# A change to a kernel

A Trainium2 kernel in Tile for eight cores. Each change is traced through the code before it is run; then its result is given, and at the end why.

## The inputs

From the reference program:

~~~python
kernel_name = 'mk_hybrid_d1_jaxref_r8_9d45ff'
~~~

The reference program's inputs, by name, type and shape, before any split over the cores:

~~~text
L0_attn_a_x: bfloat16 [8, 256, 128]
L0_attn_a_norm_scale: bfloat16 [128]
L0_attn_a_in_w: bfloat16 [128, 512]
L0_attn_a_in_b: bfloat16 [512]
L0_attn_a_conv_w: bfloat16 [4, 256]
L0_attn_a_conv_b: bfloat16 [256]
L0_attn_a_xproj_w: bfloat16 [256, 96]
L0_attn_a_dt_w: bfloat16 [64, 256]
L0_attn_a_dt_b: bfloat16 [256]
L0_attn_a_A_log: bfloat16 [256, 16]
L0_attn_a_D: bfloat16 [256]
L0_attn_a_out_w: bfloat16 [256, 128]
L0_attn_a_out_b: bfloat16 [128]
L0_attn_b_W_uv: bfloat16 [128, 640]
L0_attn_b_b_uv: bfloat16 [640]
L0_attn_b_gamma: bfloat16 [2, 128]
L0_attn_b_beta: bfloat16 [2, 128]
L0_attn_b_W_out: bfloat16 [256, 128]
L0_attn_b_b_out: bfloat16 [128]
L0_ffn_router_w: bfloat16 [128, 8]
L0_ffn_w_gate: bfloat16 [8, 128, 352]
L0_ffn_w_up: bfloat16 [8, 128, 352]
L0_ffn_w_down: bfloat16 [8, 352, 128]
~~~

## The kernel

This version passes the check below. Parts that the changes do not touch are left out, as marked.

~~~python
import concourse.bass as bass
import concourse.tile as tile
from concourse import mybir
F32 = mybir.dt.float32
BF = mybir.dt.bfloat16
ACT = mybir.ActivationFunctionType
ALU = mybir.AluOpType
P = 128
T = 256
H = 128
I = 256
N = 16
R = 64
K = 4
E = 8
INTER = 352
NT = E * INTER // P
SILU_SET = "silu_and_others"
EXP_SET = "natural_log_exp_and_others"
def input_shard_spec():
    return {"L0_attn_a_x": (("core_a", "core_b", "hbm"), None, None)}
def mixed_tiles():
    res = []
    for e in range(1, E):
        if (e * INTER) % P:
            res.append(((e * INTER) // P, e, (e * INTER) % P))
    return res
PE, AE, DVE, POOL, HW = "PE", "ACT", "DVE", "POOL", "HW"
class Root:
    def __init__(self, shape, tile=None, bank=False):
        self.shape, self.tile, self.is_bank = list(shape), tile, bank
        self.hist, self.last_mm, self.users, self.slot = [], None, [], None
class Lazy:
    def __init__(self, root, chain=(), box=None):
        self.root, self.chain, self.box = root, chain, box
    def __getitem__(self, idx):
        box = self.box
        if box is None:
            tup = idx if isinstance(idx, tuple) else (idx,)
            box = []
            for k, n in enumerate(self.root.shape):
                s = tup[k] if k < len(tup) else slice(None)
                box.append(s.indices(n)[:2] if isinstance(s, slice) else (s, s + 1))
        return Lazy(self.root, self.chain + ((None, idx, None),), box)
    def _call(self, name, *a, **kw):
        return Lazy(self.root, self.chain + ((name, a, kw),), self.box)
    def rearrange(self, *a, **kw):
        return self._call("rearrange", *a, **kw)
    def unsqueeze(self, *a):
        return self._call("unsqueeze", *a)
    def broadcast_to(self, *a):
        return self._call("broadcast_to", *a)
    def real(self, tile=None):
        o = self.root.tile if tile is None else tile
        for name, a, kw in self.chain:
            o = o[a] if name is None else getattr(o, name)(*a, **kw)
        return o
class Op:
    __slots__ = ("i", "eng", "fn", "kw", "dur", "lat", "preds", "succs", "banks", "first", "start", "xfer", "prio", "tag")
class EngineProxy:
    def __init__(self, plan, eng, real):
        self._plan, self._eng, self._real = plan, eng, real
    def __getattr__(self, name):
        def record(*args, **kw):
            for key, a in zip(("out", "value"), args):
                kw[key] = a
            return self._plan.add(self._eng, name, getattr(self._real, name), kw)
        return record
def overlap(a, b):
    return all(x[0] < y[1] and y[0] < x[1] for x, y in zip(a, b))
def covers(a, b):
    return all(x[0] <= y[0] and y[1] <= x[1] for x, y in zip(a, b))
class Plan:
    LAT = {PE: 190, AE: 150, DVE: 140, POOL: 130}
    SELF = {PE: 0, AE: 140, DVE: 125, POOL: 60}
    CAP = {"A": 3, "B": 2, "ACC": 3, "T": 3}
    def __init__(self, nc, banks):
        self.nc, self.banks, self.ops = nc, banks, []
        self.table = Root([1])
        self.vector = EngineProxy(self, DVE, nc.vector)
        self.gpsimd = EngineProxy(self, POOL, nc.gpsimd)
        self.scalar = EngineProxy(self, AE, nc.scalar)
        self.tensor = EngineProxy(self, PE, nc.tensor)
        self.sync = EngineProxy(self, HW, nc.sync)
    def bank(self, cls):
        r = Root([128, 512], bank=True)
        r.cls = cls
        return Lazy(r)
    def add(self, eng, name, fn, kw):
        op = Op()
        op.i, op.eng, op.fn, op.kw, op.tag = len(self.ops), eng, fn, kw, name
        op.preds, op.succs, op.banks, op.first, op.xfer, op.start = {}, [], [], None, 0, None
        reads, writes = [], []
        for k, v in kw.items():
            if isinstance(v, Lazy):
                (writes if k == "out" else reads).append(v)
        if name == "preload_act_table_set":
            writes.append(Lazy(self.table)[:])
        elif name == "activation" and kw["func"].name not in ("Copy", "Identity", "Relu", "Square"):
            reads.append(Lazy(self.table)[:])
        if name == "dma_start":
            op.eng = POOL if eng == POOL else HW
        self.estimate(op, name, kw)
        for v in reads:
            for o, box, w in v.root.hist:
                if w and overlap(box, v.box):
                    self.edge(o, op)
        for v in writes:
            for o, box, w in v.root.hist:
                if overlap(box, v.box):
                    self.edge(o, op)
            if eng == PE:
                if v.root.last_mm is not None:
                    self.edge(v.root.last_mm, op)
                v.root.last_mm = op
        for v in reads:
            v.root.hist.append((op, v.box, False))
        for v in writes:
            v.root.hist = [h for h in v.root.hist if h[0] is op or not covers(v.box, h[1])]
            v.root.hist.append((op, v.box, True))
        for v in reads + writes:
            r = v.root
            if r.is_bank and r not in op.banks:
                op.banks.append(r)
                if not r.users:
                    op.first = r
                r.users.append(op)
        self.ops.append(op)
        return op
    def edge(self, a, b):
        if a is not b:
            b.preds[a] = True
    def latency(self, a, b):
        if a.tag == "dma_start":
            return a.lat
        return self.SELF[a.eng] if a.eng == b.eng else self.LAT[a.eng]
    def shape(self, v):
        return v.real(self.banks[0] if v.root.is_bank else None)
    def estimate(self, op, name, kw):
        eng = op.eng
        op.lat = 0
        lazies = {k: v for k, v in kw.items() if isinstance(v, Lazy)}
        key = "in_" if name in ("bn_stats", "max") else "out"
        n = 1
        if key in lazies:
            for d in list(self.shape(lazies[key]).shape)[1:]:
                n *= d
        wide = any(v.root.is_bank or self.shape(v).dtype == mybir.dt.float32
                   for k, v in lazies.items() if not k.startswith("scalar"))
        psum = any(v.root.is_bank for v in lazies.values())
        ptr = sum(1 for k in ("scalar1", "scalar2", "scalar", "scale", "bias") if isinstance(kw.get(k), Lazy))
        if name == "dma_start":
            op.dur = 510 if eng == POOL else 377
            ap = self.shape(kw["out"])
            per = n * 2
            op.xfer = per * ap.shape[0] / 340 * (1.9 if ap.shape[-1] < 256 else 1.0)
            op.lat = 1550 + op.xfer
        elif eng == PE:
            f32 = self.shape(kw["lhsT"]).dtype == mybir.dt.float32
            op.dur = 4 * n * 0.45 + 230 if f32 else max(18, n * 0.47 + 3)
        elif name == "preload_act_table_set":
            op.dur = 1283
        elif eng == AE:
            op.dur = (51 if psum else 93) + n / 1.2 + 40 * ptr
        elif eng == DVE:
            rate = {"tensor_tensor": 1.04 if wide else 0.52, "scalar_tensor_tensor": 1.04,
                    "tensor_tensor_scan": 2.08, "memset": 0.6, "bn_stats": 1.04, "max": 0.5}.get(
                        name, 1.04 if psum else 0.52 if wide else 0.26)
            op.dur = 66 + n * rate + 60 * ptr
        else:
            pw = kw.get("op") == ALU.pow
            op.dur = 505 if pw else 125 + 0.89 * n if name == "affine_select" else 30 + 0.84 * n if name == "memset" else \
                110 + 0.8 * n + 60 * ptr
    def schedule(self, begin):
        ops = self.ops
        for o in ops:
            o.succs = []
        for o in ops:
            for p in o.preds:
                p.succs.append(o)
        for o in reversed(ops):
            o.prio = o.dur + max((self.latency(o, s) + s.prio for s in o.succs), default=0)
        best = None
        for _ in range(6):
            end, order = self.forward(begin)
            if end is not None and (best is None or end < best[0]):
                best = (end, order, {o: o.start for o in ops}, {r: r.slot for r in self.roots()})
            if end is None:
                break
            self.backward()
        self.length = best[0]
        for o in ops:
            o.start = best[2][o]
        for r, s in best[3].items():
            r.slot = s
        return best[1]
    def roots(self):
        seen = {}
        for o in self.ops:
            for r in o.banks:
                seen[r] = True
        return list(seen)
    def forward(self, begin):
        free = dict(begin)
        left = {o: len(o.preds) for o in self.ops}
        ready = {o: 0 for o in self.ops}
        cand = {e: [] for e in free}
        for o in self.ops:
            if not left[o]:
                cand[o.eng].append(o)
        slots = [0] * len(self.banks)
        used = {c: 0 for c in self.CAP}
        remaining = {r: len(r.users) for r in self.roots()}
        owner = [None] * len(self.banks)
        order, dma_free, end = [], 0, 0
        while len(order) < len(self.ops):
            pick = None
            for e, cs in cand.items():
                if not cs:
                    continue
                if e == HW:
                    o = min(cs, key=lambda o: o.i)
                    t = max(free[e], ready[o])
                    key = (t, 0, o.i)
                    if pick is None or key < pick[0]:
                        pick = (key, o, t)
                    continue
                avail = [slots[k] for k in range(len(slots)) if owner[k] is None]
                opts = []
                for o in cs:
                    r = ready[o]
                    if o.first is not None:
                        if not avail or used[o.first.cls] >= self.CAP[o.first.cls]:
                            continue
                        r = max(r, min(avail))
                    opts.append((max(free[e], r), o))
                if not opts:
                    continue
                t0 = min(t for t, _ in opts)
                t, o = max(((t, o) for t, o in opts if t <= t0 + 60), key=lambda x: (x[1].prio - (x[0] - t0), -x[1].i))
                key = (t, -o.prio, o.i)
                if pick is None or key < pick[0]:
                    pick = (key, o, t)
            if pick is None:
                return None, None
            _, o, t = pick
            o.start = t
            free[o.eng] = t + o.dur
            end = max(end, t + o.dur)
            cand[o.eng].remove(o)
            order.append(o)
            if o.first is not None:
                k = min((k for k in range(len(slots)) if owner[k] is None), key=lambda k: slots[k])
                owner[k], o.first.slot = o.first, k
                used[o.first.cls] += 1
            for r in o.banks:
                remaining[r] -= 1
                slots[r.slot] = max(slots[r.slot], t + o.dur + 120)
                if not remaining[r]:
                    owner[r.slot] = None
                    used[r.cls] -= 1
            extra = 0
            if o.tag == "dma_start":
                dma_free = max(dma_free, t + o.dur + 650) + o.xfer
                extra = dma_free + 900
            for s in o.succs:
                left[s] -= 1
                ready[s] = max(ready[s], extra or t + o.dur + self.latency(o, s))
                if not left[s]:
                    cand[s.eng].append(s)
        return end, order
    def backward(self):
        fin = {o: o.start + o.dur for o in self.ops}
        left = {o: len(o.succs) for o in self.ops}
        ready = {o: 0 for o in self.ops}
        free, cand = {}, {}
        for o in self.ops:
            free.setdefault(o.eng, 0)
            cand.setdefault(o.eng, [])
            if not left[o]:
                cand[o.eng].append(o)
        done, res = 0, {}
        while done < len(self.ops):
            pick = None
            for e, cs in cand.items():
                if not cs:
                    continue
                t0 = max(free[e], min(ready[o] for o in cs))
                o = max((o for o in cs if ready[o] <= t0), key=lambda o: (fin[o], o.i))
                if pick is None or t0 < pick[0]:
                    pick = (t0, o)
            t, o = pick
            cand[o.eng].remove(o)
            free[o.eng] = t + o.dur
            res[o] = t + o.dur
            done += 1
            for p in o.preds:
                left[p] -= 1
                ready[p] = max(ready[p], t + o.dur + self.latency(p, o))
                if not left[p]:
                    cand[p.eng].append(p)
        for o in self.ops:
            o.prio = res[o]
    def issue(self, begin, fill):
        order = self.schedule(begin)
        busy = [[] for _ in self.banks]
        for r in self.roots():
            busy[r.slot].append((min(o.start for o in r.users), max(o.start + o.dur for o in r.users) + 150))
        pe_end = begin[PE]
        for o in order:
            if o.eng == PE:
                if o.start - pe_end > 250:
                    for k, bank in enumerate(self.banks):
                        if all(b <= pe_end or a >= o.start for a, b in busy[k]):
                            fill(bank, int((o.start - pe_end) * 0.6 / 107))
                            break
                pe_end = o.start + o.dur
            kw = {k: (v.real(self.banks[v.root.slot] if v.root.is_bank else None) if isinstance(v, Lazy) else v)
                  for k, v in o.kw.items()}
            args = [kw.pop(k) for k in ("out", "value") if k in kw] if o.tag in ("matmul", "memset", "preload_act_table_set") else []
            o.fn(*args, **kw)
class Moe:
    def __init__(self, net, tag, src, dtype):
        self.net, self.tag, self.src = net, tag, src
        self.res = net.t([P, H], dtype, "res_" + tag)
        self.dW = net.t([P, E, P], BF, "dW_" + tag[-1])
        self.xs = net.t([P, E, P], BF, "xs_" + tag[-1])
        self.hd = net.t([P, NT, P], BF, "hid_" + tag[-1])
        self.sg = net.t([P, NT, P], BF, "sg_" + tag[-1])
        self.po, self.pu = None, {}
    def norm(self):
        net, nc, tag = self.net, self.net.nc, self.tag
        self.mv, self.rs = net.stats(self.src[:], tag)
        self.xc = net.t([P, H], F32, "xc_" + tag)
        nc.vector.tensor_scalar(out=self.xc[:], in0=self.src[:], scalar1=self.mv[:, 0:1], scalar2=None, op0=ALU.subtract)
    def evac(self, eng, out, in_):
        if eng is self.net.nc.scalar:
            self.net.act(out, in_, ACT.Copy)
        else:
            eng.tensor_copy(out=out, in_=in_)
    def route(self, eng):
        net = self.net
        xcT = net.t([P, P], F32, "xcT_" + self.tag)
        pt = net.bank("T")
        net.mm(pt[:, :P], self.xc[:], net.identf[:], True, True)
        self.evac(eng, xcT[:], pt[:, :P])
        self.pr = net.bank("ACC")
        net.mm(self.pr[:, :E], xcT[:], net.routerf[:], True, True)
    def scale(self):
        net = self.net
        self.xn = net.t([P, H], BF, "xn_" + self.tag)
        net.nc.vector.tensor_scalar(out=self.xn[:], in0=self.xc[:], scalar1=self.rs[:], scalar2=None, op0=ALU.mult)
    def transpose(self, eng):
        net = self.net
        self.xT = net.t([P, P], BF, "xT_" + self.tag)
        pt = net.bank("T")
        net.mm(pt[:, :P], self.xn[:], net.ident[:], True, True)
        self.evac(eng, self.xT[:], pt[:, :P])
    def top2(self):
        net, nc, tag, pr = self.net, self.net.nc, self.tag, self.pr
        top = net.t([P, 8], F32, "top" + tag)
        nmid = net.t([P, 1], F32, "nmid" + tag)
        self.d = net.t([P, E], F32, "d" + tag)
        self.sel = net.t([P, E], F32, "sel" + tag)
        nc.vector.max(out=top[:], in_=pr[:, :E])
        nc.vector.tensor_scalar(out=nmid[:], in0=top[:, 0:1], scalar1=top[:, 1:2], scalar2=0.5, op0=ALU.add, op1=ALU.mult)
        nc.vector.tensor_scalar(out=self.d[:], in0=pr[:, :E], scalar1=nmid[:], scalar2=None, op0=ALU.subtract)
        nc.vector.tensor_scalar(out=self.sel[:], in0=pr[:, :E], scalar1=top[:, 1:2], scalar2=0.5, op0=ALU.is_ge, op1=ALU.mult)
        net.act(self.d[:], self.d[:], ACT.Tanh, scale=self.rs[:])
    def weights(self):
        net = self.net
        self.we = net.t([P, E], F32, "we" + self.tag)
        net.nc.vector.scalar_tensor_tensor(out=self.we[:], in0=self.d[:], scalar=1.0, in1=self.sel[:], op0=ALU.add, op1=ALU.mult)
    def spread(self):
        for e in range(0, E, 4):
            self.net.diag(self.dW[:, e : e + 4], self.we[:, e : e + 4], 4)
    def experts(self, k):
        net, es = self.net, slice(4 * k, 4 * k + 4)
        pxs = net.bank("T")
        net.mm(pxs[:], self.xn[:], self.dW[:, es].rearrange("p e t -> p (e t)"), True, True)
        net.act(self.xs[:, es].rearrange("p e t -> p (e t)"), pxs[:], ACT.Copy)
    def gate(self, k):
        net, w = self.net, min(4, NT - 4 * k)
        wgf = net.wg[:].rearrange("p e i -> p (e i)")
        pg = net.bank("A")
        for q in range(w):
            net.mm(pg[:, q * P : (q + 1) * P], wgf[:, (4 * k + q) * P : (4 * k + q + 1) * P], self.xT[:], True, True)
        net.act(self.sg[:, 4 * k : 4 * k + w].rearrange("p g t -> p (g t)"), pg[:, : w * P], ACT.Silu)
    def up(self, k):
        net, w = self.net, min(4, NT - 4 * k)
        wuf = net.wu[:].rearrange("p e i -> p (e i)")
        pu = self.pu[k] = net.bank("B")
        for q in range(w):
            gg = 4 * k + q
            o = pu[:, q * P : (q + 1) * P]
            if gg in net.mixed:
                e, _, z = net.mixed[gg]
                net.mm(o, net.wuz[:, z, 0], self.xs[:, e - 1], True, False)
                net.mm(o, net.wuz[:, z, 1], self.xs[:, e], False, True)
            else:
                net.mm(o, wuf[:, gg * P : (gg + 1) * P], self.xs[:, gg * P // INTER], True, True)
    def hid(self, k):
        w = min(4, NT - 4 * k)
        gs = slice(4 * k, 4 * k + w)
        self.net.nc.vector.tensor_tensor(out=self.hd[:, gs].rearrange("p g t -> p (g t)"), in0=self.pu.pop(k)[:, : w * P],
                                         in1=self.sg[:, gs].rearrange("p g t -> p (g t)"), op=ALU.mult)
    def down(self, k):
        net = self.net
        if k == 0:
            self.po = net.bank("ACC")
        for g in range(4 * k, min(4 * k + 4, NT)):
            net.mm(self.po[:, :H], self.hd[:, g], net.wd[:, g], g == 0, g == NT - 1)
    def finish(self):
        self.net.nc.vector.tensor_tensor(out=self.res[:], in0=self.po[:, :H], in1=self.src[:], op=ALU.add)
class Gau:
    def __init__(self, net, s, src):
        self.net, self.s, self.src = net, s, src
        self.tag, self.ts = f"g{s}", slice(s * P, (s + 1) * P)
    def norm(self):
        self.mv, self.rs = self.net.stats(self.src[:], self.tag)
    def scale(self):
        net = self.net
        self.xn = net.t([P, H], BF, "xn_" + self.tag)
        net.nc.vector.tensor_scalar(out=self.xn[:], in0=self.src[:], scalar1=self.mv[:, 0:1], scalar2=self.rs[:],
                                    op0=ALU.subtract, op1=ALU.mult)
    transpose, evac = Moe.transpose, Moe.evac
    def qk(self):
        net, nc, g = self.net, self.net.nc, self.net.gbf
        base = net.t([P, P], BF, "base" + self.tag)
        pb = net.bank("T")
        net.mm(pb[:, :P], net.wuv[:, 512:640], self.xT[:], True, False)
        net.mm(pb[:, :P], net.buv[:, 512:640], net.ones[:, :P], False, True)
        net.act(base[:], pb[:, :P], ACT.Silu)
        nc.vector.tensor_scalar(out=net.kT[:, self.ts], in0=base[:], scalar1=g[:, 1:2], scalar2=g[:, 3:4], op0=ALU.mult, op1=ALU.add)
        nc.vector.tensor_scalar(out=net.qT[:, self.ts], in0=base[:], scalar1=g[:, 0:1], scalar2=g[:, 2:3], op0=ALU.mult, op1=ALU.add)
    def vu(self):
        net = self.net
        pv = net.bank("T")
        net.mm(pv[:, :256], self.xT[:], net.wuv[:, 256:512], True, False)
        net.mm(pv[:, :256], net.ones[:, :P], net.buv[:, 256:512], False, True)
        net.act(net.v[:, self.s], pv[:, :256], ACT.Silu)
        pu = net.bank("T")
        for c in range(2):
            cs = slice(c * P, (c + 1) * P)
            net.mm(pu[:, cs], net.wuv[:, cs], self.xT[:], True, False)
            net.mm(pu[:, cs], net.buv[:, cs], net.ones[:, :P], False, True)
        net.act(net.u[:, :, self.ts], pu[:, :T].rearrange("p (c t) -> p c t", c=2), ACT.Silu)
class Attn:
    def __init__(self, net, s, g):
        self.net, self.s, self.src, self.ts = net, s, g.src, g.ts
        self.res = net.t([P, H], F32, f"x3_{s}")
    def scores(self):
        net, nc = self.net, self.net.nc
        psc = net.bank("B")
        for j in range(2):
            net.mm(psc[:, j * P : (j + 1) * P], net.kT[:, j * P : (j + 1) * P], net.qT[:, self.ts], True, True)
        rl = net.t([P, 2 * P], BF, f"rl{self.s}")
        self.sq = net.t([P, 2, P], BF, f"sq{self.s}")
        if self.s == 0:
            nc.vector.tensor_scalar(out=rl[:], in0=psc[:, :T], scalar1=0.0, scalar2=None, op0=ALU.max)
        else:
            net.act(rl[:], psc[:, :T], ACT.Relu)
        nc.vector.tensor_tensor(out=self.sq[:].rearrange("p j n -> p (j n)"), in0=rl[:], in1=rl[:], op=ALU.mult)
    def apply(self):
        net = self.net
        pa = net.bank("A")
        for c in range(2):
            for j in range(2):
                net.mm(pa[:, c * P : (c + 1) * P], net.v[:, j, c * P : (c + 1) * P], self.sq[:, j], j == 0, j == 1)
        self.ua = net.t([P, 2, P], BF, f"ua{self.s}")
        net.nc.vector.tensor_tensor(out=self.ua[:], in0=pa[:, :T].rearrange("p (c t) -> p c t", c=2),
                                    in1=net.u[:, :, self.ts], op=ALU.mult)
    def out(self):
        net = self.net
        po = net.bank("ACC")
        net.mm(po[:, :H], self.ua[:, 0], net.w_out[:, 0], True, False)
        net.mm(po[:, :H], net.ones[:, :P], net.b_out[:], False, False)
        net.mm(po[:, :H], self.ua[:, 1], net.w_out[:, 1], False, True)
        net.nc.vector.tensor_tensor(out=self.res[:], in0=po[:, :H], in1=self.src[:], op=ALU.add)
class Net:
    def __init__(self, tc, ins, out, sb, ps):
        self.tc, self.ins, self.out, self.sb = tc, ins, out, sb
        self.nc = Plan(tc.nc, [ps.tile([P, 512], F32, name=f"bank{k}") for k in range(8)])
        self.rings = {}
    def t(self, shape, dtype, name, bufs=1):
        ring = self.rings.setdefault(name, [])
        if len(ring) < bufs:
            ring.append(Lazy(Root(shape, self.sb.tile(shape, dtype, name=f"{name}_{len(ring)}"))))
            return ring[-1]
        ring.append(ring.pop(0))
        return ring[-1]
    def bank(self, tag):
        return self.nc.bank(tag)
    def mm(self, out, lhsT, rhs, start, stop):
        return self.nc.tensor.matmul(out, lhsT=lhsT, rhs=rhs, start=start, stop=stop)
    def act(self, out, in_, func, **kw):
        return self.nc.scalar.activation(out=out, in_=in_, func=func, **kw)
    def diag(self, out, col, n):
        self.nc.gpsimd.affine_select(out=out, in_=col.unsqueeze(2).broadcast_to([P, n, P]), pattern=[[0, n], [-1, P]],
                                     base=0, channel_multiplier=1, compare_op=ALU.is_equal, fill=0.0)
    def consts(self):
        nc = self.nc
        self.mask = self.t([P, T], BF, "mask")
        nc.vector.memset(self.mask[:], 1.0)
        for k in range(1, K):
            nc.vector.memset(self.mask[: K - k, k - 1 : k], 0.0)
        self.mhalf = self.t([P, 1], F32, "mhalf")
        nc.vector.memset(self.mhalf[:], -0.5)
        self.xT = self.t([P, K - 1 + T], BF, "xT")
        nc.vector.memset(self.xT[:, : K - 1], 0.0)
        self.aall = self.t([P, 4, 4, 4, P], F32, "aall")
        nc.vector.memset(self.aall[:].rearrange("p a b c t -> p (a b c) t")[:, :, 0:1], 0.0)
    def loads(self):
        nc, i, t = self.nc, self.ins, self.t
        self.ident = self.t([P, P], BF, "ident")
        nc.gpsimd.memset(self.ident[:], 1.0)
        nc.gpsimd.affine_select(out=self.ident[:], in_=self.ident[:], pattern=[[-1, P]], base=0,
                                channel_multiplier=1, compare_op=ALU.is_equal, fill=0.0)
        sp, aq, pq = nc.sync, nc.scalar, nc.gpsimd
        row = lambda ap: ap.rearrange("(o i) -> o i", o=1)
        self.x = [t([P, H], BF, f"x{s}") for s in range(2)]
        self.in_w = t([P, 2 * I], BF, "in_w")
        self.convw_bc = t([P, K, I], BF, "convw_bc")
        self.alog = t([P, 2, N], BF, "alog")
        self.xproj = t([P, 2, R + 2 * N], BF, "xproj")
        self.dt_w = t([R + 2 * N, I], BF, "dt_w")
        self.nscale = t([P, 1], BF, "nscale")
        self.dt_b = t([P, 2], BF, "dt_b")
        self.c5 = t([P, I], BF, "c5")
        self.b5 = t([K, I], BF, "b5")
        nc.vector.memset(self.c5[:], 0.0)
        self.warm = t([P, P], BF, "warm")
        nc.vector.memset(self.warm[:], 1.0)
        self.ones = self.warm
        rows = t([P, I + H + 640 + H], BF, "rows")
        nc.vector.memset(self.dt_w[R:], 0.0)
        nc.vector.memset(rows[:], 0.0)
        self.dcol = t([P, 2], BF, "dcol")
        pq.dma_start(out=self.nscale[:], in_=i["L0_attn_a_norm_scale"][:].rearrange("(p o) -> p o", o=1))
        pq.dma_start(out=self.c5[:K], in_=i["L0_attn_a_conv_w"][:, :])
        pq.dma_start(out=self.b5[:K], in_=i["L0_attn_a_in_b"][:I].partition_broadcast(K))
        pq.dma_start(out=self.c5[K : K + 1], in_=row(i["L0_attn_a_conv_b"][:]))
# ... lines 543 to 555 left out
    def late_loads(self):
# ... lines 557 to 568 left out
        for a in range(2):
            es = slice(a * h2, (a + 1) * h2)
            sp.dma_start(out=self.wg[:, es], in_=i["L0_ffn_w_gate"][es].rearrange("e h i -> h e i"))
            sp.dma_start(out=self.wu[:, es], in_=i["L0_ffn_w_up"][es].rearrange("e h i -> h e i"))
        sp.dma_start(out=self.wd[:], in_=i["L0_ffn_w_down"][:, :, :].flatten().rearrange("(n p h) -> p n h", p=P, h=H))
        self.wuv = t([P, 640], BF, "wuv")
        sp.dma_start(out=self.wuv[:], in_=i["L0_attn_b_W_uv"][:, :])
        sp.dma_start(out=self.buv[:1], in_=row(i["L0_attn_b_b_uv"][:]))
        self.gb = t([P, 4], BF, "gb")
        sp.dma_start(out=self.gb[:, 0:2], in_=i["L0_attn_b_gamma"][:, :].rearrange("g p -> p g"), allow_slow_non_contiguous=True)
        sp.dma_start(out=self.gb[:, 2:4], in_=i["L0_attn_b_beta"][:, :].rearrange("g p -> p g"), allow_slow_non_contiguous=True)
        self.w_out = t([P, 2, H], BF, "w_out")
        sp.dma_start(out=self.w_out[:], in_=i["L0_attn_b_W_out"][:, :].rearrange("(c p) h -> p c h", p=P))
        sp.dma_start(out=self.b_out[:1], in_=row(i["L0_attn_b_b_out"][:]))
    def stats(self, src, tag, rms=False):
        nc = self.nc
        st = self.t([P, 6], F32, "st_" + tag)
        mv = self.t([P, 2], F32, "mv_" + tag)
        ve = self.t([P, 1], F32, "ve_" + tag)
        rs = self.t([P, 1], F32, "rs_" + tag)
        nc.vector.bn_stats(out=st[:], in_=src)
        nc.vector.bn_aggr(out=mv[:], in_=st[:])
        if rms:
            nc.vector.tensor_scalar(out=ve[:], in0=mv[:, 1:2], scalar1=1.0 + 1e-6, scalar2=1e-11, op0=ALU.mult, op1=ALU.add)
        else:
            nc.vector.tensor_scalar(out=ve[:], in0=mv[:, 1:2], scalar1=1e-5, scalar2=None, op0=ALU.add)
        nc.gpsimd.tensor_tensor(out=rs[:], in0=ve[:], in1=self.mhalf[:], op=ALU.pow)
        return mv, rs
    def mamba_pre(self):
        nc, t, tc = self.nc, self.t, self.tc
        ident, T3 = self.ident, (lambda ap: ap.rearrange("p (c t) -> p c t", c=2))
        nc.scalar.preload_act_table_set(EXP_SET)
        self.a_neg = t([P, 2, N], F32, "a_neg")
        self.act(self.a_neg[:], self.alog[:], ACT.Exp)
        nc.scalar.preload_act_table_set(SILU_SET)
        nsc = t([P, 1], F32, "nsc")
        wk = t([P, K, I], BF, "wk")
        xn = [t([P, H], BF, f"xn_m{s}") for s in range(2)]
        mv, rs, pt, pc = [None] * 2, [None] * 2, [None] * 2, [None] * 2
        def make_xn(s):
            nc.vector.tensor_scalar(out=xn[s][:], in0=self.x[s][:], scalar1=mv[s][:, 0:1], scalar2=rs[s][:],
                                    op0=ALU.subtract, op1=ALU.mult)
            pt[s] = self.bank("T")
            self.mm(pt[s][:, :P], xn[s][:], ident[:], True, True)
        def make_wk(c):
            cs = slice(c * P, (c + 1) * P)
            nc.vector.tensor_tensor(out=wk[:, :, cs], in0=self.in_w[:, cs].unsqueeze(1).broadcast_to([P, K, P]),
                                    in1=self.convw_bc[:, :, cs], op=ALU.mult)
        def make_xT(s):
            nc.vector.tensor_scalar(out=self.xT[:, K - 1 + s * P : K - 1 + (s + 1) * P], in0=pt[s][:, :P], scalar1=nsc[:],
                                    scalar2=None, op0=ALU.mult)
        def conv_mm(s, c):
            cs = slice(c * P, (c + 1) * P)
            for k in range(K):
                self.mm(pc[s][:, cs], wk[:, k, cs], self.xT[:, s * P + k : s * P + k + P], k == 0, False)
            self.mm(pc[s][:, cs], self.c5[:, cs], self.mask[:, s * P : (s + 1) * P], False, True)
        for s in range(2):
            mv[s], rs[s] = self.stats(self.x[s][:], f"m{s}", rms=True)
            if s == 0:
                nc.vector.tensor_copy(out=nsc[:], in_=self.nscale[:])
        nc.gpsimd.tensor_tensor(out=self.c5[:K], in0=self.c5[:K], in1=self.b5[:], op=ALU.mult)
        px = self.bank("B")
        make_xn(0)
        for c in range(2):
            self.mm(px[: R + 2 * N, c * P : (c + 1) * P], self.xproj[:, c, :], ident[:], True, True)
        make_xT(0)
        make_wk(0)
        pc[0], pc[1] = self.bank("A"), self.bank("A")
        conv_mm(0, 0)
        make_xn(1)
        make_wk(1)
        make_xT(1)
        nc.vector.tensor_scalar(out=self.a_neg[:], in0=self.a_neg[:], scalar1=-1.0, scalar2=None, op0=ALU.mult)
        dtb = t([P, 2], F32, "dtb")
        xpT = t([R + 2 * N, 2, P], BF, "xpT")
# ... lines 644 to 648 left out
        for q in range(4):
            self.diag(self.dA[:, 0, 4 * q : 4 * q + 4], self.a_neg[:, 0, 4 * q : 4 * q + 4], 4)
        pw = self.bank("ACC")
        self.act(xpT[:].rearrange("p c i -> p (c i)"), px[: R + 2 * N, :T], ACT.Copy)
        conv_mm(0, 1)
        self.act(conv[:, :, :P], T3(pc[0][:, :T]), ACT.Silu)
        conv_mm(1, 0)
        conv_mm(1, 1)
        for c in range(2):
            self.mm(pw[:, c * I : (c + 1) * I], xpT[:, c], self.dt_w[:], True, True)
        nc.vector.tensor_copy(out=dtb[:], in_=self.dt_b[:])
        nc.vector.tensor_copy(out=wz[:].rearrange("p c i -> p (c i)"), in_=pw[:])
        self.act(conv[:, :, P:], T3(pc[1][:, :T]), ACT.Silu)
        nc.scalar.preload_act_table_set(EXP_SET)
        self.bc = t([P, 2, 2 * N], F32, "bc")
# ... lines 664 to 668 left out
        def z_mm(s):
            ts = slice(s * P, (s + 1) * P)
            pz[s] = self.bank("ACC")
            for c in range(2):
                cs = slice(c * P, (c + 1) * P)
                for k in range(2):
                    self.mm(pz[s][:, cs], wz[:, k, cs], conv[:, k, ts], k == 0, k == 1)
        def bc_mm(s):
            pb[s] = self.bank("T")
            for c in range(2):
                self.mm(pb[s][:, : 2 * N], conv[:, c, s * P : (s + 1) * P], self.xproj[:, c, R:], c == 0, c == 1)
        def z_min(s, c):
            ts = slice(s * P, (s + 1) * P)
            nc.vector.tensor_scalar(out=zm[:, c, ts], in0=pz[s][:, c * P : (c + 1) * P], scalar1=dtb[:, c : c + 1], scalar2=30.0,
                                    op0=ALU.add, op1=ALU.min)
        def bc_evac(s):
            nc.vector.tensor_copy(out=self.bc[:, s], in_=pb[s][:, : 2 * N])
        def z_exp(s, cr):
            ts = slice(s * P, (s + 1) * P)
            self.act(zm[:, cr, ts], zm[:, cr, ts], ACT.Exp)
        def z_ln(s, cr):
            ts = slice(s * P, (s + 1) * P)
            self.act(zm[:, cr, ts], zm[:, cr, ts], ACT.Ln, bias=1.0)
        def z_delta(s, c):
            ts = slice(s * P, (s + 1) * P)
            nc.vector.scalar_tensor_tensor(out=self.delta[:, c, ts], in0=pz[s][:, c * P : (c + 1) * P], scalar=dtb[:, c : c + 1],
                                           in1=zm[:, c, ts], op0=ALU.add, op1=ALU.max)
            nc.vector.tensor_tensor(out=dx[:, c, ts], in0=self.delta[:, c, ts], in1=conv[:, c, ts], op=ALU.mult)
        def dx_t(s, c, pd):
            self.mm(pd[:, c * P : (c + 1) * P], dx[:, c, s * P : (s + 1) * P], ident[:], True, True)
        c0, c1, cc = slice(0, 1), slice(1, 2), slice(0, 2)
# ... lines 700 to 759 left out
    def idx(self, j):
        return j // 8, (j // 4) % 2, j % 4
    def expo(self, j):
        s, c, q = self.idx(j)
        pe = self.bank("A")
        for r in range(4):
            self.mm(pe[:, r * P : (r + 1) * P], self.dA[:, c, 4 * q + r], self.delta[:, c, s * P : (s + 1) * P], True, True)
        self.act(self.aall[:, s * 2 + c, q, :, 1:], pe[:].rearrange("p (r t) -> p r t", r=4)[:, :, 1:], ACT.Exp)
    def dbx(self, j):
        s, c, q = self.idx(j)
        pb = self.pb[j] = self.bank("B")
        self.mm(pb[:], self.dxT[:, s, c], self.dB[:, s, 4 * q : 4 * q + 4].rearrange("p n t -> p (n t)"), True, s == 0)
        if s == 1:
            self.mm(pb[:].rearrange("p (r t) -> p r t", r=4)[:, :, 0], self.ident[:], self.ah[:, c, 4 * q : 4 * q + 4], False, True)
    def scan(self, j):
        s, c, q = self.idx(j)
        self.nc.vector.tensor_tensor_scan(
            out=self.h[:, s, c, 4 * q : 4 * q + 4].rearrange("p r t -> p (r t)"),
            data0=self.aall[:, s * 2 + c, q].rearrange("p r t -> p (r t)"),
            data1=self.pb.pop(j)[:], initial=0.0, op0=ALU.mult, op1=ALU.add)
    def carry(self, c):
        self.nc.gpsimd.tensor_tensor(out=self.ah[:, c], in0=self.a0[:, c], in1=self.h[:, 0, c, :, P - 1], op=ALU.mult)
    def tr(self, j):
        s, c, q = self.idx(j)
        ph = self.bank("T")
        for r in range(4):
            self.mm(ph[:, r * P : (r + 1) * P], self.h[:, s, c, 4 * q + r], self.ident[:], True, True)
        hT = self.hT[j] = self.t([P, 4, P], BF, "hT", bufs=10)
        self.act(hT[:].rearrange("p r i -> p (r i)"), ph[:], ACT.Copy)
    def cm(self, j):
        s, c, q = self.idx(j)
        if q == 0:
            self.pys[s, c] = self.bank("ACC")
        hT = self.hT.pop(j)
        for r in range(4):
            self.mm(self.pys[s, c][:, :P], hT[:, r], self.dC[:, s, 4 * q + r], q == 0 and r == 0, q == 3 and r == 3)
        if q == 0:
            self.mm(self.pys[s, c][:, :P], self.dD[:, c], self.conv[:, c, s * P : (s + 1) * P], False, False)
    def ssm_out(self, s, c):
        ts = slice(s * P, (s + 1) * P)
        self.nc.vector.tensor_tensor(out=self.ssm[:, c, ts], in0=self.pys[s, c][:, :P], in1=self.gate[:, c, ts], op=ALU.mult)
    def gates(self):
        for s in range(2):
            pg = self.bank("A")
            for c in range(2):
                cs = slice(c * P, (c + 1) * P)
                self.mm(pg[:, cs], self.in_w[:, I + c * P : I + (c + 1) * P], self.xT[:, K - 1 + s * P : K - 1 + (s + 1) * P], True, False)
                self.mm(pg[:, cs], self.in_bg[:, cs], self.ones[:, :P], False, True)
            self.act(self.gate[:, :, s * P : (s + 1) * P], pg[:, :T].rearrange("p (c t) -> p c t", c=2), ACT.Silu)
    def out_proj(self, s):
        ts = slice(s * P, (s + 1) * P)
        po = self.bank("ACC")
        self.mm(po[:, :H], self.ssm[:, 0, ts], self.out_w[:, 0], True, False)
        self.mm(po[:, :H], self.ones[:, :P], self.out_b[:], False, False)
        self.mm(po[:, :H], self.ssm[:, 1, ts], self.out_w[:, 1], False, True)
        self.nc.vector.tensor_tensor(out=self.x1[s][:], in0=po[:, :H], in1=self.x[s][:], op=ALU.add)
    def pad_up(self):
        nc = self.nc
        self.mixed = {g: (e, sp, k) for k, (g, e, sp) in enumerate(mixed_tiles())}
        self.wuz = self.t([P, len(self.mixed), 2, P], BF, "wuz")
        nc.gpsimd.memset(self.wuz[:], 0.0)
        wuf = self.wu[:].rearrange("p e i -> p (e i)")
        for g, (e, sp, k) in self.mixed.items():
            nc.gpsimd.tensor_copy(out=self.wuz[:, k, 0, :sp], in_=wuf[:, g * P : g * P + sp])
            nc.gpsimd.tensor_copy(out=self.wuz[:, k, 1, sp:], in_=wuf[:, g * P + sp : (g + 1) * P])
    def gau_consts(self):
        nc, t = self.nc, self.t
        self.gbf = t([P, 4], F32, "gbf")
        nc.gpsimd.tensor_copy(out=self.gbf[:], in_=self.gb[:])
        nc.gpsimd.tensor_scalar(out=self.gbf[:, 0:1], in0=self.gbf[:, 0:1], scalar1=1.0 / T, scalar2=None, op0=ALU.mult)
        nc.gpsimd.tensor_scalar(out=self.gbf[:, 2:3], in0=self.gbf[:, 2:3], scalar1=1.0 / T, scalar2=None, op0=ALU.mult)
        self.routerf = t([P, E], F32, "routerf")
        nc.gpsimd.tensor_copy(out=self.routerf[:], in_=self.router[:])
        self.qT = t([P, T], BF, "qT")
        self.kT = t([P, T], BF, "kT")
        self.v = t([P, 2, 256], BF, "v")
        self.u = t([P, 2, T], BF, "u")
    def run(self):
        self.body()
        tc, plan = self.tc, self.nc
        with tc.manual_schedule(engines={mybir.EngineType.PE, mybir.EngineType.Activation, mybir.EngineType.DVE,
                                         mybir.EngineType.Pool}):
            plan.issue({PE: 300, AE: 1520, DVE: 80, POOL: 20, HW: 0}, self.fill)
        self.gather()
    def fill(self, bank, n):
        warm = self.warm.real()
        for w in [4] * (n // 4) + [1] * (n % 4):
            self.tc.nc.tensor.matmul(bank[:, : w * P].rearrange("p (a b) -> p a b", a=w), lhsT=warm[:],
                                     rhs=warm[:].unsqueeze(1).broadcast_to([P, w, P]), start=True, stop=True)
    def body(self):
        tc, nc, t = self.tc, self.nc, self.t
        self.pb, self.hT, self.pys = {}, {}, {}
        self.h = t([P, 2, 2, N, P], BF, "h")
# ... lines 853 to 861 left out
        tr, cm = self.tr, self.cm
        self.act(self.a0[:], self.a0[:], ACT.Exp)
        nx = 9
        for k in range(3, 8):
# ... lines 866 to 871 left out
            if k == 3:
                for q in range(4):
                    self.diag(self.dB[:, 1, 4 * q : 4 * q + 4], self.bc[:, 1, 4 * q : 4 * q + 4], 4)
                self.carry(0)
                self.diag(self.dD[:], self.dcol[:], 2)
                for q in range(4):
                    self.diag(self.dC[:, 1, 4 * q : 4 * q + 4], self.bc[:, 1, N + 4 * q : N + 4 * q + 4], 4)
            if k == 7:
                nc.scalar.preload_act_table_set(SILU_SET)
# ... lines 881 to 1009 left out
    def gather(self):
        tc, nc = self.tc, self.tc.nc
        every = [self.sb.tile([P, 8, H], BF, name=f"every{s}") for s in range(2)]
        with tc.collective(replica_groups=[list(range(8))], shared_outs=[e[:] for e in every], sems=2) as cc:
            for s in range(2):
                cc.remote_dma_broadcast_einops(every[s][:], self.x4[s][:].real(), remote_sem=cc.sems[s], repeat="R p f -> S p R f")
            for s in range(2):
                cc.wait_inc(cc.sems[s], 16, acquire=[every[s][:]])
        for s in range(2):
            nc.sync.dma_start(out=self.out[:, s * P : (s + 1) * P, :].rearrange("r p h -> p r h"), in_=every[s][:])
def kernel(tc: tile.TileContext, ins: dict, outs: list) -> None:
    with tc.tile_pool(name="sb", bufs=1) as sb, tc.tile_pool(name="ps", bufs=1, space=bass.MemoryType.PSUM) as ps:
        Net(tc, ins, outs[0], sb, ps).run()
~~~

## The check

Each version is built for the chip and then run in the instruction-level simulator with its race detector on. The run must end, and the outputs must be finite and agree with the reference within bounds. A version can fail by a data race, a semaphore race, a deadlock, NaN or inf, wrong values, a read of memory that it has not written, or a refusal by the build. The simulator fills memory that was never written with NaN and refuses most reads of bytes that still belong to an earlier tile. Tile gives a tile its slot at its first write; tiles of one tag take their slots in the order in which the code first writes them, while other ready work may be reordered; a deadlock over slots is found when the kernel is built. The race detector takes semaphore waits and drains, with what follows from them, as order. Queue order serves between TensorE's matmuls and transposes, except in the row-tile case below; on another engine it does not order a compute instruction's write after an earlier compute instruction's read, whatever the distance. It also counts as data races, when nothing orders them, two engines on one PSUM bank and 32-partition quadrant, reads included; two matmuls from different row tiles of one tiling mode into one bank and quadrant; and two Pool instructions in which different Q7 cores both read or both write the same 16 partitions, the cores being counted from each operand's start partition. A wait on an engine's compute instruction covers its earlier compute instructions. Most reads of SBUF or PSUM bytes last written under another tensor's name are refused, padding included.

## Change 1, to the kernel above

~~~diff
--- before.py
+++ after.py
@@ -15,6 +15,7 @@
 E = 8
 INTER = 352
 NT = E * INTER // P
+RMS = 1.0 + 1e-6
 SILU_SET = "silu_and_others"
 EXP_SET = "natural_log_exp_and_others"
 def input_shard_spec():
@@ -56,7 +57,7 @@
             o = o[a] if name is None else getattr(o, name)(*a, **kw)
         return o
 class Op:
-    __slots__ = ("i", "eng", "fn", "kw", "dur", "lat", "preds", "succs", "banks", "first", "start", "xfer", "prio", "tag")
+    __slots__ = ("i", "eng", "fn", "kw", "dur", "lat", "preds", "succs", "banks", "first", "start", "xfer", "prio", "tag", "work")
 class EngineProxy:
     def __init__(self, plan, eng, real):
         self._plan, self._eng, self._real = plan, eng, real
@@ -73,6 +74,7 @@
 class Plan:
     LAT = {PE: 190, AE: 150, DVE: 140, POOL: 130}
     SELF = {PE: 0, AE: 140, DVE: 125, POOL: 60}
+    WARM = 5000
     CAP = {"A": 3, "B": 2, "ACC": 3, "T": 3}
     def __init__(self, nc, banks):
         self.nc, self.banks, self.ops = nc, banks, []
@@ -101,6 +103,7 @@
         if name == "dma_start":
             op.eng = POOL if eng == POOL else HW
         self.estimate(op, name, kw)
+        op.work = op.dur
         for v in reads:
             for o, box, w in v.root.hist:
                 if w and overlap(box, v.box):
@@ -154,7 +157,7 @@
             ap = self.shape(kw["out"])
             per = n * 2
             op.xfer = per * ap.shape[0] / 340 * (1.9 if ap.shape[-1] < 256 else 1.0)
-            op.lat = 1550 + op.xfer
+            op.lat = (1900 if eng == POOL else 1550) + op.xfer
         elif eng == PE:
             f32 = self.shape(kw["lhsT"]).dtype == mybir.dt.float32
             op.dur = 4 * n * 0.45 + 230 if f32 else max(18, n * 0.47 + 3)
@@ -168,7 +171,7 @@
                         name, 1.04 if psum else 0.52 if wide else 0.26)
             op.dur = 66 + n * rate + 60 * ptr
         else:
-            pw = kw.get("op") == ALU.pow
+            pw = ALU.pow in (kw.get("op"), kw.get("op1"))
             op.dur = 505 if pw else 125 + 0.89 * n if name == "affine_select" else 30 + 0.84 * n if name == "memset" else \
                 110 + 0.8 * n + 60 * ptr
     def schedule(self, begin):
@@ -179,7 +182,7 @@
             for p in o.preds:
                 p.succs.append(o)
         for o in reversed(ops):
-            o.prio = o.dur + max((self.latency(o, s) + s.prio for s in o.succs), default=0)
+            o.prio = 1e6 if o is self.first else o.dur + max((self.latency(o, s) + s.prio for s in o.succs), default=0)
         best = None
         for _ in range(6):
             end, order = self.forward(begin)
@@ -245,6 +248,8 @@
                 return None, None
             _, o, t = pick
             o.start = t
+            if o.eng == PE:
+                o.dur = o.work * (1.0 if t > self.WARM else 2.0)
             free[o.eng] = t + o.dur
             end = max(end, t + o.dur)
             cand[o.eng].remove(o)
@@ -261,8 +266,8 @@
                     used[r.cls] -= 1
             extra = 0
             if o.tag == "dma_start":
-                dma_free = max(dma_free, t + o.dur + 650) + o.xfer
-                extra = dma_free + 900
+                dma_free = max(dma_free, t + o.dur + (900 if o.eng == POOL else 650)) + o.xfer
+                extra = dma_free + 1000
             for s in o.succs:
                 left[s] -= 1
                 ready[s] = max(ready[s], extra or t + o.dur + self.latency(o, s))
@@ -300,7 +305,7 @@
                 if not left[p]:
                     cand[p.eng].append(p)
         for o in self.ops:
-            o.prio = res[o]
+            o.prio = 1e6 if o is self.first else res[o]
     def issue(self, begin, fill):
         order = self.schedule(begin)
         busy = [[] for _ in self.banks]
@@ -312,7 +317,7 @@
                 if o.start - pe_end > 250:
                     for k, bank in enumerate(self.banks):
                         if all(b <= pe_end or a >= o.start for a, b in busy[k]):
-                            fill(bank, int((o.start - pe_end) * 0.6 / 107))
+                            fill(bank, int((o.start - pe_end) * (0.9 if pe_end < self.WARM else 0.7) / 107))
                             break
                 pe_end = o.start + o.dur
             kw = {k: (v.real(self.banks[v.root.slot] if v.root.is_bank else None) if isinstance(v, Lazy) else v)
@@ -372,13 +377,14 @@
         self.we = net.t([P, E], F32, "we" + self.tag)
         net.nc.vector.scalar_tensor_tensor(out=self.we[:], in0=self.d[:], scalar=1.0, in1=self.sel[:], op0=ALU.add, op1=ALU.mult)
     def spread(self):
-        for e in range(0, E, 4):
-            self.net.diag(self.dW[:, e : e + 4], self.we[:, e : e + 4], 4)
+        for e in range(0, E, 2):
+            self.net.diag(self.dW[:, e : e + 2], self.we[:, e : e + 2], 2)
     def experts(self, k):
-        net, es = self.net, slice(4 * k, 4 * k + 4)
-        pxs = net.bank("T")
-        net.mm(pxs[:], self.xn[:], self.dW[:, es].rearrange("p e t -> p (e t)"), True, True)
-        net.act(self.xs[:, es].rearrange("p e t -> p (e t)"), pxs[:], ACT.Copy)
+        net = self.net
+        for e in (4 * k, 4 * k + 2):
+            pxs = net.bank("T")
+            net.mm(pxs[:, : 2 * P], self.xn[:], self.dW[:, e : e + 2].rearrange("p e t -> p (e t)"), True, True)
+            net.act(self.xs[:, e : e + 2].rearrange("p e t -> p (e t)"), pxs[:, : 2 * P], ACT.Copy)
     def gate(self, k):
         net, w = self.net, min(4, NT - 4 * k)
         wgf = net.wg[:].rearrange("p e i -> p (e i)")
@@ -504,8 +510,6 @@
         nc.vector.memset(self.mask[:], 1.0)
         for k in range(1, K):
             nc.vector.memset(self.mask[: K - k, k - 1 : k], 0.0)
-        self.mhalf = self.t([P, 1], F32, "mhalf")
-        nc.vector.memset(self.mhalf[:], -0.5)
         self.xT = self.t([P, K - 1 + T], BF, "xT")
         nc.vector.memset(self.xT[:, : K - 1], 0.0)
         self.aall = self.t([P, 4, 4, 4, P], F32, "aall")
@@ -530,7 +534,7 @@
         self.b5 = t([K, I], BF, "b5")
         nc.vector.memset(self.c5[:], 0.0)
         self.warm = t([P, P], BF, "warm")
-        nc.vector.memset(self.warm[:], 1.0)
+        nc.first = nc.vector.memset(self.warm[:], 1.0)
         self.ones = self.warm
         rows = t([P, I + H + 640 + H], BF, "rows")
         nc.vector.memset(self.dt_w[R:], 0.0)
@@ -580,19 +584,14 @@
         self.w_out = t([P, 2, H], BF, "w_out")
         sp.dma_start(out=self.w_out[:], in_=i["L0_attn_b_W_out"][:, :].rearrange("(c p) h -> p c h", p=P))
         sp.dma_start(out=self.b_out[:1], in_=row(i["L0_attn_b_b_out"][:]))
-    def stats(self, src, tag, rms=False):
+    def stats(self, src, tag, eps=1e-5):
         nc = self.nc
         st = self.t([P, 6], F32, "st_" + tag)
         mv = self.t([P, 2], F32, "mv_" + tag)
-        ve = self.t([P, 1], F32, "ve_" + tag)
         rs = self.t([P, 1], F32, "rs_" + tag)
         nc.vector.bn_stats(out=st[:], in_=src)
         nc.vector.bn_aggr(out=mv[:], in_=st[:])
-        if rms:
-            nc.vector.tensor_scalar(out=ve[:], in0=mv[:, 1:2], scalar1=1.0 + 1e-6, scalar2=1e-11, op0=ALU.mult, op1=ALU.add)
-        else:
-            nc.vector.tensor_scalar(out=ve[:], in0=mv[:, 1:2], scalar1=1e-5, scalar2=None, op0=ALU.add)
-        nc.gpsimd.tensor_tensor(out=rs[:], in0=ve[:], in1=self.mhalf[:], op=ALU.pow)
+        nc.gpsimd.tensor_scalar(out=rs[:], in0=mv[:, 1:2], scalar1=eps, scalar2=-0.5, op0=ALU.add, op1=ALU.pow)
         return mv, rs
     def mamba_pre(self):
         nc, t, tc = self.nc, self.t, self.tc
@@ -623,9 +622,9 @@
                 self.mm(pc[s][:, cs], wk[:, k, cs], self.xT[:, s * P + k : s * P + k + P], k == 0, False)
             self.mm(pc[s][:, cs], self.c5[:, cs], self.mask[:, s * P : (s + 1) * P], False, True)
         for s in range(2):
-            mv[s], rs[s] = self.stats(self.x[s][:], f"m{s}", rms=True)
+            mv[s], rs[s] = self.stats(self.x[s][:], f"m{s}", eps=1e-11 / RMS)
             if s == 0:
-                nc.vector.tensor_copy(out=nsc[:], in_=self.nscale[:])
+                nc.vector.tensor_scalar(out=nsc[:], in0=self.nscale[:], scalar1=RMS**-0.5, scalar2=None, op0=ALU.mult)
         nc.gpsimd.tensor_tensor(out=self.c5[:K], in0=self.c5[:K], in1=self.b5[:], op=ALU.mult)
         px = self.bank("B")
         make_xn(0)
@@ -817,7 +816,8 @@
         nc = self.nc
         self.mixed = {g: (e, sp, k) for k, (g, e, sp) in enumerate(mixed_tiles())}
         self.wuz = self.t([P, len(self.mixed), 2, P], BF, "wuz")
-        nc.gpsimd.memset(self.wuz[:], 0.0)
+        for k in range(len(self.mixed)):
+            nc.gpsimd.memset(self.wuz[:, k], 0.0)
         wuf = self.wu[:].rearrange("p e i -> p (e i)")
         for g, (e, sp, k) in self.mixed.items():
             nc.gpsimd.tensor_copy(out=self.wuz[:, k, 0, :sp], in_=wuf[:, g * P : g * P + sp])
@@ -839,8 +839,8 @@
         tc, plan = self.tc, self.nc
         with tc.manual_schedule(engines={mybir.EngineType.PE, mybir.EngineType.Activation, mybir.EngineType.DVE,
                                          mybir.EngineType.Pool}):
-            plan.issue({PE: 300, AE: 1520, DVE: 80, POOL: 20, HW: 0}, self.fill)
-        self.gather()
+            plan.issue({PE: 400, AE: 1520, DVE: 80, POOL: 460, HW: 0}, self.fill)
+            self.gather()
     def fill(self, bank, n):
         warm = self.warm.real()
         for w in [4] * (n // 4) + [1] * (n % 4):
~~~

### Trace

1. The hunks, in order.
 - `RMS` is a new constant. `Op.__slots__` gains `work`. `Plan.WARM = 5000`.
 - `add` stores `op.work = op.dur`. `estimate` changes the DMA latency and the test for pow.
 - `schedule` and `backward` give `self.first` priority 1e6. `forward` sets `o.dur` of a PE op to 1x or 2x `work`, and the DMA time model changes.
 - `issue` passes larger counts to `fill`.
 - `spread` and `experts` go from groups of 4 to groups of 2 (`dW`, `xs`, class "T" banks).
 - `mhalf` is removed. `nc.first` names the memset of `warm`.
 - `stats` drops `ve` and uses one Pool `tensor_scalar` with add and pow. `nsc` takes `RMS**-0.5`.
 - The memset of `wuz` is split per `k`.
 - `begin` has new PE and POOL times. `gather()` moves inside `manual_schedule`.

2. `nc.first` and the slots. In `loads`, `nc = self.nc` is the `Plan`, and `record` returns `self._plan.add(...)`, which ends in `return op`. So `plan.first` is an `Op`, set in recording before `issue` calls `schedule`. It is a different attribute from the `first` slot of `Op`. `work` is in the slots, so its assignment is legal.

3. Could `fill` read `warm` before it is written? `fill` is emitted just ahead of a PE op in `order`. The memset of `warm` has no predecessor. DVE begins at 80, and 1e6 beats every other candidate in `max(... prio - (t - t0))`. It starts at 80, and PE begins at 400. The pick takes the smallest time over the engines, so the memset enters `order` before the first PE op. The semaphore then comes from Tile, since `warm` is an ordinary tile. The new priority makes this firmer.

4. Changing `o.dur` inside `forward`. `best` keeps starts and slots, but not durations. After six rounds `o.dur` belongs to the last round while `o.start` belongs to the best one. Can `fill` then strike a live bank?
 - The test is `b <= pe_end or a >= o.start`, used only where `o.start - pe_end > 250`.
 - A printed root's first user is a matmul. PE starts rise along `order`, so `a >= o.start` puts that matmul at `o` or later, whatever its duration.
 - For the other arm, the last user has start + dur + 150 <= `pe_end` < `o.start` - 250. Its start is more than 400 before `o`. Picks go by time with a window of 60, so it stands ahead of `o` in `order`.
 - A stale duration moves `b` or `pe_end` by at most a factor of two on PE, and neither inequality on starts breaks.
 
 The mismatch costs only the quality of the filler.

5. Fill and bank collisions. A fill writes `bank[:, : w * P]`, at most 512 fp32, with `start=True, stop=True`. That is one bank, which is the limit the Trainium skill's PSUM page gives for a matmul output. The banks are Tile tiles, so accesses of one bank by PE and another engine receive waits from program order. The larger factor, 0.9 against 0.6, adds only matmuls of the same shape. The next owner's first matmul has `start=True`, so stale bits do no harm.

6. `spread` and `experts`.
 - For e = 0, 2, 4, 6 `diag` writes `dW[:, e:e+2]` from `we[:, e:e+2]` broadcast to [P, 2, P], pattern `[[0, 2], [-1, P]]`. All eight experts are covered.
 - `experts(0)` runs e = 0, 2 and `experts(1)` runs e = 4, 6. Each matmul has 256 columns into its own "T" bank, and Copy writes `xs[:, e:e+2]`. The shapes agree: [P, 256] on both sides.
 - Pool affine_select touches SBUF only, and ACT reads PSUM, so both are legal.

7. Could the extra "T" roots make `forward` return None in its first round, so that `best[0]` fails?
 - `up(1)` covers tiles 4 to 7. Tile 5 is mixed (704 // 128 = 5, remainder 64) and needs `xs` 1 and 2, now in two pairs. So `up(1)` may take a "B" bank at tile 4 and wait for the pair (2, 3).
 - That pair needs a "T" bank. Caps are A 3, B 2, ACC 3, so eight banks can momentarily be taken.
 - The "A" roots in the MoE (`gate`) need only `wg`, `xT` and the Silu, so they drain without "T" and hand banks back. Each "T" root is matmul then evacuation, so it drains too.
 - The older code had the like in `up(2)`: tile 11 lies at 1408 = 4 * 352, which needs `xs` 4 after a start on `xs` 2 and 3.
 
 No cycle of classes is formed. In the scan, `dbx` for s = 1 waits on `carry`, which waits on s = 0 scans; there two early "B" claims could block, and only the priorities steer this. The printed lines give no sign that the new times reverse s = 0 and s = 1. Some uncertainty remains.

8. `stats`. Old: (var * RMS + 1e-11)^-0.5. New: (var + 1e-11 / RMS)^-0.5, followed by `nsc` times RMS^-0.5. The product is RMS^-0.5 * (var + 1e-11 / RMS)^-0.5, the same number. `make_xT` applies `nsc` to `pt`, the transpose of `xn`. Default `eps=1e-5` serves `Moe.norm` and `Gau.norm` as before. The operands `mv[:, 1:2]` and `rs` are fp32 in SBUF; `mv` is written by `bn_aggr`, and the edge comes from its box. Pool already ran pow in the passing kernel and `tensor_scalar` in `gau_consts`. The Trainium skill does not say whether Pool takes pow as `op1`; nothing printed forbids it. The printed uses of `mhalf` are all removed; parts of `loads` and other regions are left out.

9. `wuz`. `mixed_tiles` gives six entries, e = 4 having remainder 0. Six memsets write `wuz[:, k]`, each [P, 2, P], so all is covered. The copies into `wuz[:, k, 0, :sp]` and `wuz[:, k, 1, sp:]` overlap box k, and `overlap` makes the edges, which put each copy after its memset. Tile adds the wait. Both start on partition 0, so each Q7 core meets its own partitions.

10. `gather` inside the manual block. `plan.issue` has emitted every op before `self.gather()` is called, so program order is as before: broadcast of `x4[0]` and `x4[1]`, then both waits of 16, then the sync DMAs. Sends precede waits on every core, so no core waits on a peer that has yet to send because of its own wait. `every` is acquired by `cc.wait_inc(..., acquire=...)` before the output DMA. SP is not among the manual engines, and Tile still derives its dependencies. The printed lines show no rule against a collective there.

11. The DMA latencies, `begin` and the pow estimate alter order and slot choice only. Data edges stay in `preds`, and real waits come from Tile on the emitted order.

12. Weighing: no fault was met. The riskiest new access is the filler's read of `warm` and write of a bank chosen with stale durations; it is closed by priority 1e6 and by the test `b <= pe_end or a >= o.start`. What remains is a possible refusal of pow as `op1`, of the collective in the manual block, or a stuck `forward`. The forecast is a pass.

Verdict before the run: it passes the check (chance of passing: 86 in 100).

### Result

The version was refused by the build.

~~~text
AssertionError: tensor_scalar on nc.gpsimd: op0=add and op1=pow must each be one of bypass, add, subtract, mult, max, min, is_equal, is_gt, is_ge, is_le, is_lt, the Pool engine's TENSOR_SCALAR op set (neuron-cc: NCC_IXCG966 "Instruction engine check failed (Pool)"; a bit-vector op pair is a Vector-engine-only form there, NCC_IBIR766). not_equal and the bit-vector ops run on nc.vector.tensor_scalar; divide, pow, mod and abs_max on neither engine's tensor_scalar
~~~

## Trying a fix

The build rejects a `tensor_scalar` on `nc.gpsimd` with `op0=add` and `op1=pow`: the message lists the set allowed on Pool, pow is outside it, and it adds that pow runs on neither engine's `tensor_scalar`. The only printed call of that form is the new line in `stats`. Step 8 took it as allowed because Pool already ran pow, but that was `tensor_tensor`, a different instruction; step 12 kept it only as a risk. Moving the line to `nc.vector` would be refused too. A repair with the accepted Pool `tensor_tensor` must supply var + eps in a tensor, and a tensor exponent of -0.5. So `ve` and `mhalf` return, while the new `eps` argument and the `RMS` factor in `nsc` stay. The other printed Pool `tensor_scalar` calls, in `gau_consts`, use only mult.

~~~diff
--- before.py
+++ after.py
@@ -511,4 +511,6 @@
         for k in range(1, K):
             nc.vector.memset(self.mask[: K - k, k - 1 : k], 0.0)
+        self.mhalf = self.t([P, 1], F32, "mhalf")
+        nc.vector.memset(self.mhalf[:], -0.5)
         self.xT = self.t([P, K - 1 + T], BF, "xT")
         nc.vector.memset(self.xT[:, : K - 1], 0.0)
@@ -592,5 +594,7 @@
         nc.vector.bn_stats(out=st[:], in_=src)
         nc.vector.bn_aggr(out=mv[:], in_=st[:])
-        nc.gpsimd.tensor_scalar(out=rs[:], in0=mv[:, 1:2], scalar1=eps, scalar2=-0.5, op0=ALU.add, op1=ALU.pow)
+        ve = self.t([P, 1], F32, "ve_" + tag)
+        nc.vector.tensor_scalar(out=ve[:], in0=mv[:, 1:2], scalar1=eps, scalar2=None, op0=ALU.add)
+        nc.gpsimd.tensor_tensor(out=rs[:], in0=ve[:], in1=self.mhalf[:], op=ALU.pow)
         return mv, rs
     def mamba_pre(self):
~~~

Pow returns to the Pool `tensor_tensor` form that the first kernel passed with, and the add runs on DVE as it did for `Moe` and `Gau`. The algebra with `eps=1e-11 / RMS` and `RMS**-0.5` is unchanged. `ve` and `mhalf` take the small space they had before. The refusal may have hidden a stuck `forward` over the bank classes, or trouble with `gather` inside the manual block. Both look less likely than a pass. Chance of passing: 84 in 100.

The patched version passed the check.

The run confirms that the refusal is gone and that the doubts over `forward` and over `gather` inside the manual block hid no second fault; the patched version was not run on a chip. The patch cures the fault and adds no wait beyond the data edges of the restored ops. It gives up the fused `stats` and the removal of `ve` and `mhalf`; `eps`, `RMS` and the other hunks stay. No other printed place needs mending.

## Why change 1 failed

The set of ops belongs to the pair of instruction and engine, and it is the build's message that gives it. Before the change, `nc.vector` did the additions and the Pool `tensor_tensor` took its exponent from `self.mhalf`, so pow never stood in a `tensor_scalar`. `record` only stores the call; the builder sees it at `o.fn(*args, **kw)` in `Plan.issue`, so the refusal comes after scheduling, most likely at the first such op issued.

On a chip. The build refuses this version, so no program exists and nothing reaches a chip.

The trace in hindsight. Step 8 went wrong. It wrote "Pool already ran pow in the passing kernel and `tensor_scalar` in `gau_consts`" and then "nothing printed forbids it". That joined two separate permissions into one. The old code paid for a `mhalf` tile and its memset only to supply -0.5 as a tensor, a hint that the scalar form was unavailable. The step closed on the absence of a rule, and step 12 kept it as a bare possibility at 86.

Step 5's statement that accesses of one bank by PE and another engine receive waits from program order was not tested by the refused build; the patched version keeps the same `fill` and met no race. Step 7's doubt about `forward` did not come true either: the patched version keeps the same `spread` and `experts` and was scheduled.

Step 10 counts the two `cc.wait_inc` calls as waits. They only declare the counts and hold no engine; it is the output DMAs, which read `every`, that wait for them. Its conclusion that no core waits on a peer that has yet to send because of its own wait still stands. Step 11 says that the time estimates alter order and slot choice only; through `o.start` and `pe_end` in `issue` they also set where fills go and how many there are.

To carry over. When a change fuses an op into another instruction, check that op against the set which that instruction allows on that engine; pow accepted in a Pool `tensor_tensor` says nothing of pow in a Pool `tensor_scalar`.
